# A change to a kernel

A Trainium2 kernel in Tile for eight cores. Each change is traced through the code before it is run; then its result is given, and at the end why.

## The inputs

From the reference program:

~~~python
kernel_name = 'mk_audio_tower_d1_tok_audfeat2048_r4_b63ad5'
~~~

The reference program's inputs, by name, type and shape, before any split over the cores:

~~~text
x: bfloat16 [128, 375, 64]
L0_tok_W: bfloat16 [1024, 512]
L0_tok_b: bfloat16 [512]
L0_tok_g1: bfloat16 [1024]
L0_tok_b1: bfloat16 [1024]
L0_tok_g2: bfloat16 [512]
L0_tok_b2: bfloat16 [512]
L0_attn_Wq: bfloat16 [512, 16, 128]
L0_attn_Wk: bfloat16 [512, 4, 128]
L0_attn_Wv: bfloat16 [512, 4, 128]
L0_attn_Wo: bfloat16 [2048, 512]
L0_ffn_gate_w: bfloat16 [512, 8]
L0_ffn_w1: bfloat16 [8, 512, 448]
L0_ffn_w2: bfloat16 [8, 448, 512]
L0_ffn_w3: bfloat16 [8, 512, 448]
L0_ffn_sw1: bfloat16 [512, 448]
L0_ffn_sw2: bfloat16 [448, 512]
L0_ffn_sw3: bfloat16 [512, 448]
L0_ffn_expert_bias: bfloat16 [8]
~~~

## The kernel

This version passes the check below.

~~~python
from contextlib import ExitStack
from concourse import mybir
import concourse.bass as bass
from concourse.masks import make_identity
from concourse.replica_groups import get_cc_xor_peer_info
F32 = mybir.dt.float32
F32R = mybir.dt.float32r
I32 = mybir.dt.int32
ET = mybir.EngineType
BF = mybir.dt.bfloat16
ACT = mybir.ActivationFunctionType
ALU = mybir.AluOpType
AX = mybir.AxisListType
NB = 16
NP = 23
NT = NB * NP
TS = [(0, 128), (128, 128), (256, 112)]
H, G, D = 16, 4, 128
E, HID = 8, 448
KB = 1024
EW = 3584 + 2048
def input_shard_spec():
    return {"x": (("core_a", "core_b", "hbm"), None, None)}
def kernel(tc, ins, outs):
    nc = tc.nc
    out = outs[0]
    x = ins["x"]
    with tc.sbuf_pool(name="wexp", bufs=1) as o1, tc.sbuf_pool(name="ovB", bufs=1) as ob, \
         tc.sbuf_pool(name="ovC", bufs=1) as oc, \
         tc.sbuf_pool(name="wts", bufs=1) as wp, tc.sbuf_pool(name="act", bufs=1) as ap, \
         tc.sbuf_pool(name="tmp", bufs=2) as tp:
        nc.scalar.preload_act_table_set("natural_log_exp_and_others")
        ident = wp.tile([128, 128], BF, name="ident")
        make_identity(nc, ident[:])
        xt = [o1.tile([128, 1024], BF, name=f"xt{i}", offset=2 * KB * i) for i in range(3)]
        wtok = o1.tile([128, 8, 512], BF, name="wtok", offset=6 * KB)
        wr = o1.tile([128, 8, 512], F32R, name="wr", offset=14 * KB)
        xT = o1.tile([128, 8, NT], F32R, name="xT", offset=30 * KB)
        def load_x(q, i, row, b0, nb, p0, np_):
            src = x[b0:b0 + nb, p0 * 16:(p0 + np_) * 16, :].rearrange("b (p i) f -> b p (i f)", i=16)
            dst = xt[i][row:row + nb * np_, :]
            if nb == 1:
                q.dma_start(out=dst, in_=src[0])
            else:
                q.dma_start(out=dst.rearrange("(b p) f -> b p f", p=np_), in_=src)
        vecs = wp.tile([16, 128], BF, name="vecs")
        brow = wp.tile([1, 512], BF, name="brow")
        pieces = []
        for b in range(NB):
            t0 = b * NP
            while t0 < (b + 1) * NP:
                i = t0 // 128
                t1 = min((b + 1) * NP, (i + 1) * 128)
                pieces.append((i, t0 - i * 128, b, 1, t0 - b * NP, t1 - t0))
                t0 = t1
        nc.sync.dma_start(out=vecs[0:8, :], in_=ins["L0_tok_g1"].rearrange("(k p) -> k p", p=128))
        nc.scalar.dma_start(out=vecs[8:16, :], in_=ins["L0_tok_b1"].rearrange("(k p) -> k p", p=128))
        wsrc = ins["L0_tok_W"].rearrange("(k p) h -> p k h", p=128)
        qs = [nc.sync, nc.scalar]
        for j in range(4):
            load_x(qs[j % 2], *pieces[j])
        for j in range(4, 12):
            load_x(nc.gpsimd, *pieces[j])
        for j in range(4):
            qs[j % 2].dma_start(out=wtok[:, 2 * j:2 * j + 2, :], in_=wsrc[:, 2 * j:2 * j + 2, :])
        for j in range(12, len(pieces)):
            load_x(qs[j % 2], *pieces[j])
        nc.scalar.dma_start(out=brow[:], in_=ins["L0_tok_b"].rearrange("(o h) -> o h", o=1))
        bc = o1.tile([128, 2, 512], BF, name="bc", offset=42 * KB)
        for j, nm in enumerate(["L0_tok_g2", "L0_tok_b2"]):
            nc.gpsimd.dma_start(out=bc[:, j, :], in_=ins[nm][:].partition_broadcast(128))
        ebias = wp.tile([128, 8], BF, name="ebias")
        nc.gpsimd.dma_start(out=ebias[:], in_=ins["L0_ffn_expert_bias"][:].partition_broadcast(128))
        wk = ob.tile([128, 4, 512], BF, name="wk", offset=0)
        nc.sync.dma_start(out=wk[:], in_=ins["L0_attn_Wk"].rearrange("(k p) h d -> p k (h d)", p=128))
        wv = ob.tile([128, 4, 512], BF, name="wv", offset=4 * KB)
        nc.sync.dma_start(out=wv[:], in_=ins["L0_attn_Wv"].rearrange("(k p) h d -> p k (h d)", p=128))
        wq = [oc.tile([128, 4, 512], BF, name=f"wq{g}", offset=4 * g * KB) for g in range(G)]
        qsrc = ins["L0_attn_Wq"].rearrange("(k p) h d -> p k (h d)", p=128)
        for g in range(G):
            nc.sync.dma_start(out=wq[g][:], in_=qsrc[:, :, g * 512:(g + 1) * 512])
        wo = [ob.tile([128, 4, 512], BF, name=f"wo{g}", offset=(8 + 4 * g) * KB) for g in range(G)]
        osrc = ins["L0_attn_Wo"].rearrange("(h p) c -> p h c", p=128)
        for g in range(G):
            nc.sync.dma_start(out=wo[g][:], in_=osrc[:, 4 * g:4 * g + 4, :])
        wg = wp.tile([128, 4, 8], BF, name="wg")
        nc.sync.dma_start(out=wg[:], in_=ins["L0_ffn_gate_w"].rearrange("(k p) e -> p k e", p=128))
        def load_ffn(t, s1, s3, s2):
            a = t[:, 0:3584].rearrange("p (k c) -> p k c", k=4)
            c = t[:, 3584:EW].rearrange("p (k c) -> p k c", k=4)
            s1 = s1.rearrange("(k p) h -> p k h", p=128)
            s3 = s3.rearrange("(k p) h -> p k h", p=128)
            nc.sync.dma_start(out=a[:, :, 0:384], in_=s1[:, :, 0:384])
            nc.sync.dma_start(out=a[:, :, 512:896], in_=s3[:, :, 0:384])
            nc.sync.dma_start(out=a[:, :, 384:448], in_=s3[:, :, 384:448])
            nc.sync.dma_start(out=a[:, :, 448:512], in_=s1[:, :, 384:448])
            nc.sync.dma_start(out=c[:, 0:3, :], in_=s2[0:384, :].rearrange("(k p) c -> p k c", p=128))
            nc.sync.dma_start(out=c[0:64, 3, :], in_=s2[384:448, :])
        wsh = wp.tile([128, EW], BF, name="wsh")
        load_ffn(wsh[:], ins["L0_ffn_sw1"], ins["L0_ffn_sw3"], ins["L0_ffn_sw2"])
        identF = wp.tile([128, 128], F32, name="identF")
        nc.vector.tensor_copy(identF[:], ident[:])
        ones = wp.tile([128, 128], BF, name="ones")
        nc.vector.memset(ones[:], 1.0)
        eps6 = wp.tile([128, 1], F32, name="eps6")
        nc.vector.memset(eps6[:], 1e-6)
        eps5 = wp.tile([128, 1], F32, name="eps5")
        nc.vector.memset(eps5[:], 1e-5)
        lnsc = wp.tile([128, 1], F32, name="lnsc")
        nc.vector.memset(lnsc[:], -0.5 * 4.852030263919617)
        iota8 = wp.tile([128, 3, 8], F32, name="iota8")
        nc.gpsimd.iota(iota8[:], pattern=[[0, 3], [1, 8]], base=0, channel_multiplier=0,
                       allow_small_or_imprecise_dtypes=True)
        wgr = wp.tile([128, 4, 8], F32R, name="wgr")
        tri = wp.tile([128, 128], BF, name="tri")
        nc.gpsimd.memset(tri[:], 1.0)
        nc.gpsimd.affine_select(tri[:], tri[:], pattern=[[1, 128]], compare_op=ALU.is_gt, fill=0.0, base=0,
                                channel_multiplier=-1)
        ones8 = wp.tile([128, 8], F32, name="ones8")
        nc.vector.memset(ones8[:], 1.0)
        slotid = wp.tile([128, 6], F32, name="slotid")
        nc.gpsimd.iota(slotid[:], pattern=[[128, 6]], base=0, channel_multiplier=1, allow_small_or_imprecise_dtypes=True)
        rsel = wp.tile([2, 2, 128], F32, name="rsel")
        nc.vector.tensor_copy(rsel[:], identF[0:2, 0:2].unsqueeze(2).to_broadcast([2, 2, 128]))
        def rstd_of(var, eps, P, nm):
            r = tp.tile([128, 1], F32, name="rs_" + nm, tag="rstd", bufs=6)
            nc.scalar.activation(r[:P], var, ACT.Ln, bias=eps[:P])
            nc.scalar.activation(r[:P], r[:P], ACT.Exp, scale=-0.5)
            return r
        def stats(src_chunks, P):
            nch = len(src_chunks)
            st = tp.tile([128, nch, 6], F32, name="st", tag=f"st{nch}", bufs=3)
            for j, s in enumerate(src_chunks):
                nc.vector.bn_stats(st[:P, j, :], s)
            mv = tp.tile([128, 2], F32, name="mv", tag="mv", bufs=6)
            nc.vector.bn_aggr(mv[:P], st[:P])
            return mv
        def neg_mean_rstd(mv, r, P):
            nb = tp.tile([128, 1], F32, name="nb", tag="nb", bufs=4)
            nc.vector.tensor_scalar(nb[:P], mv[:P, 0:1], r[:P], -1.0, ALU.mult, ALU.mult)
            return nb
        h1 = [ap.tile([128, 512], F32, name=f"h1_{i}") for i in range(3)]
        OC = 16 * KB
        xqT = oc.tile([128, 4, NT], BF, name="xqT", offset=OC)
        xqP = oc.tile([128, 4, NB, 32], BF, name="xqP", offset=OC + 3 * KB)
        kT = oc.tile([128, G, NT], BF, name="kT", offset=OC + 7 * KB)
        vt = oc.tile([128, 4, 512], BF, name="vt", offset=OC + 10 * KB)
        PB = 55 * KB
        oT = oc.tile([128, H, NT], BF, name="oT", offset=OC + 14 * KB)
        nc.gpsimd.memset(xqP[:], 0.0)
        gb = wp.tile([128, 16], F32, name="gb")
        gbr = wp.tile([128, 8, 2], F32R, name="gbr")
        pick1 = wp.tile([1, 2], BF, name="pick1")
        nc.vector.memset(pick1[:], 0.0)
        nc.vector.memset(pick1[:, 1:2], 1.0)
        cs = o1.tile([2, 512], F32R, name="cs", offset=47 * KB)
        with tc.psum_pool(name="ps1", bufs=1) as pp:
            mstack = ExitStack()
            mstack.enter_context(tc.manual_schedule(engines={ET.PE, ET.DVE, ET.Activation}))
            warm = o1.tile([128, 512], BF, name="warm", offset=60 * KB)
            nc.vector.memset(warm[:], 0.0)
            pwm = pp.tile([128, 512], F32, name="pwm", tag="mm", bufs=3)
            for j in range(10):
                nc.tensor.matmul(pwm[:], warm[:, 0:128], warm[:], start=True, stop=True)
            pv_ = pp.tile([128, 16], BF, name="pvec", tag="sm", bufs=2)
            nc.tensor.transpose(pv_[:], vecs[:], ident[0:16, 0:16])
            nc.vector.tensor_copy(gb[:], pv_[:])
            nc.vector.tensor_copy(gbr[:], pv_[:].rearrange("p (t k) -> p k t", t=2))
            mx_, ep_ = {}, {}
            def emit_xt(i):
                t0, P = TS[i]
                for q in range(2):
                    ptr = pp.tile([128, 4, 128], BF, name="ptr", tag="tr", bufs=2)
                    for k in range(4):
                        nc.tensor.transpose(ptr[:, k, :P], xt[i][:P, (4 * q + k) * 128:(4 * q + k + 1) * 128], ident[:P, :P])
                    for k in range(4):
                        kk = 4 * q + k
                        if k % 2:
                            nc.scalar.activation(xT[:, kk, t0:t0 + P], ptr[:, k, :P], ACT.Copy, scale=gb[:, kk:kk + 1])
                        else:
                            nc.vector.tensor_scalar_mul(xT[:, kk, t0:t0 + P], ptr[:, k, :P], gb[:, kk:kk + 1])
            def emit_stats(i):
                t0, P = TS[i]
                mv = stats([xt[i][:P, 0:512], xt[i][:P, 512:1024]], P)
                ms = tp.tile([128, 2], F32, name="ms", tag="ms", bufs=3)
                nc.vector.tensor_scalar_mul(ms[:P, 0:1], mv[:P, 0:1], -1.0)
                nc.scalar.activation(ms[:P, 1:2], mv[:P, 1:2], ACT.Ln, bias=eps6[:P])
                nc.scalar.activation(ms[:P, 1:2], ms[:P, 1:2], ACT.Exp, scale=0.5)
                epb = tp.tile([128, 1], F32, name="epb", tag="epb", bufs=3)
                nc.vector.tensor_scalar(epb[:P], mv[:P, 1:2], 1e-6, 1e-6, ALU.add, ALU.mult)
                ep_[i] = epb
                mx_[i] = ms
            def emit_al(i):
                t0, P = TS[i]
                pm = pp.tile([2, 128], F32, name="pm", tag="sm", bufs=2)
                nc.tensor.transpose(pm[:, :P], mx_[i][:P, :], identF[:P, :P])
                al = tp.tile([2, 128], F32R, name="al", tag="al", bufs=3)
                nc.vector.tensor_copy(al[:, :P], pm[:, :P])
                mx_[i] = al
            def conv(k):
                if k % 2:
                    nc.scalar.copy(wr[:, k, :], wtok[:, k, :])
                else:
                    nc.vector.tensor_copy(wr[:, k, :], wtok[:, k, :])
            pcs = pp.tile([2, 512], F32, name="pcs", tag="cs", bufs=1)
            pw = [pp.tile([128, 512], F32, name=f"ps{i}", tag="mm", bufs=3) for i in range(3)]
            def mm_tok(i, k):
                t0, P = TS[i]
                nc.tensor.matmul(pw[i][:P], xT[:, k, t0:t0 + P], wr[:, k, :], start=(k == 0), stop=False)
            def aug(i):
                t0, P = TS[i]
                nc.tensor.matmul(pw[i][:P], mx_[i][:, :P], cs[:], start=False, stop=True)
            emit_xt(0)
            for k in range(4):
                conv(k)
            emit_xt(1)
            for k in range(4, 8):
                conv(k)
            for k in range(8):
                nc.tensor.matmul(pcs[:], gbr[:, k, :], wr[:, k, :], start=(k == 0), stop=False)
                mm_tok(0, k)
            nc.tensor.matmul(pcs[:], pick1[:], brow[:], start=False, stop=True)
            emit_stats(0)
            emit_xt(2)
            nc.scalar.copy(cs[:], pcs[:])
            emit_al(0)
            for k in range(2):
                mm_tok(1, k)
            aug(0)
            emit_stats(1)
            emit_al(1)
            for k in range(2, 8):
                mm_tok(1, k)
            aug(1)
            emit_stats(2)
            emit_al(2)
            for k in range(8):
                mm_tok(2, k)
            aug(2)
            mvs, rr, xqs = {}, {}, {}
            def st_a(i):
                t0, P = TS[i]
                mv = stats([pw[i][:P]], P)
                r = tp.tile([128, 1], F32, name="rs_b", tag="rstd", bufs=6)
                nc.scalar.activation(r[:P], mv[:P, 1:2], ACT.Ln, bias=ep_[i][:P])
                nc.scalar.activation(r[:P], r[:P], ACT.Exp, scale=-0.5)
                mvs[i], rr[i] = mv, r
            def st_b(i):
                t0, P = TS[i]
                hh = o1.tile([128, 512], F32, name=f"hh{i}", offset=(51 + 2 * i) * KB)
                nc.vector.scalar_tensor_tensor(hh[:P], pw[i][:P], mvs[i][:P, 0:1], bc[:P, 0, :], ALU.subtract, ALU.mult)
                nc.vector.scalar_tensor_tensor(h1[i][:P], hh[:P], rr[i][:P], bc[:P, 1, :], ALU.mult, ALU.add)
                mv = stats([h1[i][:P]], P)
                rr[i] = rstd_of(mv[:P, 1:2], eps5, P, "c")
                mvs[i] = mv
            def st_n(i):
                t0, P = TS[i]
                xq = o1.tile([128, 512], BF, name=f"xq{i}", offset=(57 + i) * KB)
                nc.vector.tensor_scalar(xq[:P], h1[i][:P], mvs[i][:P, 0:1], rr[i][:P], ALU.subtract, ALU.mult)
                pt2 = pp.tile([128, 4, 128], BF, name="pt2", tag="tr", bufs=2)
                for k in range(4):
                    nc.tensor.transpose(pt2[:, k, :P], xq[:P, k * 128:(k + 1) * 128], ident[:P, :P])
                nc.scalar.copy(xqT[:, :, t0:t0 + P], pt2[:, :, :P])
            st_a(0)
            st_b(0)
            st_a(1)
            st_n(0)
            st_b(1)
            st_a(2)
            st_n(1)
            st_b(2)
            st_n(2)
            mstack.close()
        h2 = h1
        xfT = oc.tile([128, 4, NT], BF, name="xfT", offset=0)
        xfB = oc.tile([128, 3, 512], BF, name="xfB", offset=9 * KB)
        xfR = oc.tile([128, 4, NT], F32R, name="xfR", offset=3 * KB)
        with tc.psum_pool(name="ps2", bufs=1) as pp:
            def mm_bank():
                return pp.tile([128, 512], F32, name="mmb", tag="mm", bufs=4)
            nc.vector.tensor_copy(xqP[:, :, :, 0:NP], xqT[:].rearrange("p k (b t) -> p k b t", t=NP))
            ks, pks_ = [], []
            for g in range(G):
                pk = mm_bank()
                pks_.append(pk)
                for k in range(4):
                    nc.tensor.matmul(pk[:, :256], wk[:, k, g * 128:(g + 1) * 128], xqT[:, k, :256],
                                     start=(k == 0), stop=(k == 3))
            for g in range(G):
                pk = pks_[g]
                for k in range(4):
                    nc.tensor.matmul(pk[:, 256:NT], wk[:, k, g * 128:(g + 1) * 128], xqT[:, k, 256:NT],
                                     start=(k == 0), stop=(k == 3))
                kr = o1.tile([128, NT], BF, name=f"kr{g}", offset=60 * KB + g * 736)
                nc.vector.tensor_copy(kr[:], pk[:, :NT])
                ksq = o1.tile([128, NT], BF, name=f"ksq{g}", offset=63 * KB + g * 736)
                nc.scalar.activation(ksq[:], pk[:, :NT], ACT.Square)
                ks.append((kr, ksq))
            prob = [o1.tile([92, NB, 32], BF, name=f"prob{g}", offset=PB + g * KB) for g in range(G)]
            for g in range(G):
                nc.gpsimd.memset(prob[g][:], 0.0)
            wx = {}
            def load_expert(e):
                wx[e] = o1.tile([128, EW], BF, name=f"wx{e}", offset=11 * e * KB)
                nc.gpsimd.memset(wx[e][64:128, EW - 512:EW], 0.0)
                load_ffn(wx[e][:], ins["L0_ffn_w1"][e], ins["L0_ffn_w3"][e], ins["L0_ffn_w2"][e])
            for e in (6, 7, 0, 1, 2, 3, 4):
                load_expert(e)
            def emit_k2(g):
                kr, ksq = ks[g]
                pks = pp.tile([128, 512], F32, name="pks", tag="S", bufs=1)
                nc.tensor.matmul(pks[:, :NT], ones[:], ksq[:], start=True, stop=True)
                rk = tp.tile([128, NT], F32, name="rk", tag="rk", bufs=2)
                nc.scalar.activation(rk[:], pks[:, :NT], ACT.Ln, bias=eps6[:], scale=1.0 / 128)
                nc.scalar.activation(rk[:], rk[:], ACT.Exp, scale=-0.5)
                nc.vector.tensor_mul(kT[:, g, :], kr[:], rk[:])
            def emit_v(bb):
                pvv = mm_bank()
                for k in range(4):
                    nc.tensor.matmul(pvv[:], xqP[:, k, 4 * bb:4 * bb + 4, :], wv[:, k, :], start=(k == 0), stop=(k == 3))
                nc.scalar.copy(vt[:, bb, :], pvv[:])
            st_ = {}
            def emit_q(g):
                qT = tp.tile([128, NB, 4, NP], BF, name="qT", tag="qT")
                qsq = tp.tile([128, NB, 4, NP], BF, name="qsq", tag="qsq")
                for hh_ in range(4):
                    pq = mm_bank()
                    for k in range(4):
                        nc.tensor.matmul(pq[:, :NT], wq[g][:, k, hh_ * 128:(hh_ + 1) * 128], xqT[:, k, :NT],
                                         start=(k == 0), stop=(k == 3))
                    pqv = pq[:, :NT].rearrange("p (b t) -> p b t", t=NP)
                    if hh_ % 2 == 0:
                        nc.vector.tensor_copy(qT[:, :, hh_, :], pqv)
                    else:
                        nc.scalar.copy(qT[:, :, hh_, :], pqv)
                nc.vector.tensor_mul(qsq[:], qT[:], qT[:])
                st_["q", g] = (qT, qsq)
            def emit_s(g):
                qT, qsq = st_["q", g]
                pS = pp.tile([92, 512], F32, name="pS", tag="S", bufs=1)
                S = pS[:, 0:NT].rearrange("p (b t) -> p b t", t=NP)
                pr = pS[:, NT:NT + NB]
                for b in range(NB):
                    nc.tensor.matmul(S[:, b, :], qT[:, b], kT[:, g, b * NP:(b + 1) * NP],
                                     start=True, stop=True)
                for b in range(NB):
                    nc.tensor.matmul(pr[:, b:b + 1], qsq[:, b], ones[:, 0:1], start=True, stop=True)
                rq = tp.tile([92, NB], F32, name="rq", tag="rq")
                nc.scalar.activation(rq[:], pr, ACT.Ln, bias=eps6[:92], scale=1.0 / 128)
                nc.scalar.activation(rq[:], rq[:], ACT.Exp, bias=lnsc[:92], scale=-0.5)
                mx = tp.tile([92, NB], F32, name="mx", tag="mx")
                nc.vector.reduce_max(mx[:], S, axis=AX.X)
                sc = tp.tile([92, NB, NP], F32, name="sc", tag="sc")
                nc.vector.tensor_sub(sc[:], S, mx[:].unsqueeze(2).to_broadcast([92, NB, NP]))
                nc.vector.tensor_mul(sc[:], sc[:], rq[:].unsqueeze(2).to_broadcast([92, NB, NP]))
                nc.scalar.activation(sc[:], sc[:], ACT.Exp)
                st_["s", g] = sc
            def emit_p(g):
                sc = st_["s", g]
                sm = tp.tile([92, NB], F32, name="sm", tag="sm")
                nc.vector.reduce_sum(sm[:], sc[:], axis=AX.X)
                nc.vector.reciprocal(sm[:], sm[:])
                nc.vector.tensor_mul(prob[g][:, :, 0:NP], sc[:], sm[:].unsqueeze(2).to_broadcast([92, NB, NP]))
            def emit_t(g):
                pT = pp.tile([128, 4, 92], BF, name="pT", tag="mm", bufs=4)
                for bb in range(4):
                    nc.tensor.transpose(pT[:, bb, :], prob[g][:, 4 * bb:4 * bb + 4, :], ident[:92, :92])
                PT = tp.tile([128, 4, 92], BF, name="PT", tag="PT")
                nc.vector.tensor_copy(PT[:], pT[:])
                st_["t", g] = PT
            def emit_pv(g):
                PT = st_["t", g]
                for j in range(4):
                    po = mm_bank()
                    for bb in range(4):
                        nc.tensor.matmul(po[:, bb * 92:(bb + 1) * 92],
                                         vt[32 * j:32 * j + NP, bb, g * 128:(g + 1) * 128],
                                         PT[32 * j:32 * j + NP, bb, :], start=True, stop=True)
                    dst = oT[:, 4 * g:4 * g + 4, :].rearrange("p h (bb j t) -> p j bb h t", j=4, t=NP)[:, j]
                    src = po[:, :NT].rearrange("p (bb h t) -> p bb h t", h=4, t=NP)
                    if j % 2:
                        nc.scalar.copy(dst, src)
                    else:
                        nc.vector.tensor_copy(dst, src)
            nc.gpsimd.memset(xfB[96:128, 2, :], 0.0)
            pso = [pp.tile([128, 512], F32, name=f"pso{i}", tag=f"wo{i}", bufs=1) for i in range(3)]
            def emit_res(i):
                t0, P = TS[i]
                nc.tensor.matmul(pso[i][:P], identF[:P, :P], h1[i][:P], start=True, stop=False)
            def emit_wo(g, i):
                t0, P = TS[i]
                for h in range(4 * g, 4 * g + 4):
                    nc.tensor.matmul(pso[i][:P], oT[:, h, t0:t0 + P], wo[g][:, h % 4, :], start=False, stop=(h == H - 1))
            emit_k2(0)
            emit_q(0)
            emit_k2(1)
            emit_v(0)
            emit_v(1)
            emit_k2(2)
            emit_v(2)
            emit_v(3)
            emit_k2(3)
            emit_s(0)
            emit_q(1)
            emit_p(0)
            emit_s(1)
            emit_t(0)
            emit_q(2)
            emit_pv(0)
            emit_p(1)
            emit_s(2)
            emit_t(1)
            emit_q(3)
            emit_pv(1)
            emit_p(2)
            emit_s(3)
            for i in range(3):
                emit_res(i)
            emit_t(2)
            emit_wo(0, 0)
            emit_wo(1, 0)
            emit_pv(2)
            emit_p(3)
            emit_wo(0, 1)
            emit_wo(1, 1)
            emit_wo(2, 0)
            emit_t(3)
            emit_wo(2, 1)
            emit_pv(3)
            emit_wo(0, 2)
            mstack = ExitStack()
            mstack.enter_context(tc.manual_schedule(engines={ET.PE, ET.DVE, ET.Activation}))
            emit_wo(3, 0)
            emit_wo(3, 1)
            mvs, rr, xfs = {}, {}, {}
            def ln_a(i):
                t0, P = TS[i]
                mvs[i] = stats([pso[i][:P]], P)
                rr[i] = rstd_of(mvs[i][:P, 1:2], eps5, P, "d")
            def ln_b(i):
                t0, P = TS[i]
                xf = tp.tile([128, 512], F32, name="xf", tag="hh", bufs=2)
                nc.vector.tensor_scalar(xf[:P], pso[i][:P], mvs[i][:P, 0:1], rr[i][:P], ALU.subtract, ALU.mult)
                nc.gpsimd.tensor_copy(xfB[:P, i, :], xf[:P])
                xfs[i] = xf
            def ln_t(i):
                t0, P = TS[i]
                xf = xfs[i]
                pt2 = mm_bank()
                p4 = pt2[:].rearrange("p (k t) -> p k t", k=4)
                for k in range(4):
                    nc.tensor.transpose(p4[:, k, :P], xf[:P, k * 128:(k + 1) * 128], identF[:P, :P])
                nc.scalar.copy(xfR[:, :, t0:t0 + P], p4[:, :, :P])
                nc.vector.tensor_copy(xfT[:, :, t0:t0 + P], p4[:, :, :P])
            ln_a(0)
            emit_wo(1, 2)
            ln_a(1)
            ln_b(0)
            emit_wo(2, 2)
            emit_wo(3, 2)
            ln_t(0)
            ln_b(1)
            ln_a(2)
            ln_t(1)
            ln_b(2)
            ln_t(2)
            for i, (t0, P) in enumerate(TS):
                nc.scalar.copy(h2[i][:P], pso[i][:P])
            mstack.close()
        load_expert(5)
        nc.vector.tensor_copy(wgr[:], wg[:])
        lg = ap.tile([128, 3, 8], F32, name="lg")
        nc.vector.memset(lg[:], 0.0)
        mine = oc.tile([128, 3, 512], BF, name="mine", offset=12 * KB)
        nc.gpsimd.memset(mine[96:128, 2, :], 0.0)
        every = ob.tile([128, 8, 3, 512], BF, name="every", offset=0)
        s12b = oc.tile([128, 2, NT], F32, name="s12b", offset=3 * KB)
        iota1 = oc.tile([128, NT], F32, name="iota1", offset=6 * KB)
        hS = oc.tile([128, 4, NT], BF, name="hS", offset=OC)
        slF = [oc.tile([128, 4, NT], BF, name=f"slF{i}", offset=OC + (3 + 3 * i) * KB) for i in range(2)]
        bbF = [oc.tile([128, 4, NT], BF, name=f"bbF{i}", offset=OC + (9 + 3 * i) * KB) for i in range(2)]
        yTc = oc.tile([128, 4, 2 * NT + NT], BF, name="yTc", offset=OC + 15 * KB)
        with tc.psum_pool(name="ps4", bufs=1) as pp:
            def mm_bank():
                return pp.tile([128, 512], F32, name="mmc", tag="mm", bufs=5)
            for t in slF + bbF:
                nc.gpsimd.memset(t[:], 0.0)
            nc.gpsimd.iota(iota1[:], pattern=[[1, NT]], base=1, channel_multiplier=0, allow_small_or_imprecise_dtypes=True)
            ytb = [pp.tile([128, 512], F32, name=f"ytb{i}") for i in range(2)]
            for t in ytb:
                nc.vector.memset(t[:, 256:NT], 0.0)
            def shared_mm(c0, c1):
                n = c1 - c0
                a = wsh[:, 0:3584].rearrange("p (k c) -> p k c", k=4)
                banks = []
                for j, col in enumerate((0, 512, 128, 640, 256, 768, 384)):
                    pw = ytb[j - 5] if j >= 5 else mm_bank()
                    for k in range(4):
                        nc.tensor.matmul(pw[:, :n], a[:, k, col:col + 128], xfT[:, k, c0:c1], start=(k == 0), stop=(k == 3))
                    banks.append(pw)
                return banks
            def shared_act(banks, c0, c1):
                n = c1 - c0
                for m in range(4):
                    sl = slF[m % 2]
                    pa = banks[2 * m]
                    if m < 3:
                        pg = banks[2 * m + 1]
                        nc.scalar.activation(sl[:, m, c0:c1], pa[:, :n], ACT.Silu)
                        nc.vector.tensor_mul(hS[:, m, c0:c1], sl[:, m, c0:c1], pg[:, :n])
                    else:
                        nc.scalar.activation(sl[0:64, m, c0:c1], pa[64:128, :n], ACT.Silu)
                        nc.vector.tensor_mul(hS[0:64, m, c0:c1], sl[0:64, m, c0:c1], pa[0:64, :n])
            def shared_out(i):
                t0, P = TS[i]
                c = wsh[:, 3584:EW].rearrange("p (k c) -> p k c", k=4)
                py = mm_bank()
                for k in range(4):
                    hi = 64 if k == 3 else 128
                    nc.tensor.matmul(py[:P], hS[0:hi, k, t0:t0 + P], c[0:hi, k, :], start=(k == 0), stop=(k == 3))
                nc.vector.tensor_add(h2[i][:P], py[:P], h2[i][:P])
            pl = pp.tile([128, 3, 8], F32, name="pl", tag="pl")
            for i, (t0, P) in enumerate(TS):
                for k in range(4):
                    nc.tensor.matmul(pl[:P, i, :], xfR[:, k, t0:t0 + P], wgr[:, k, :], start=(k == 0), stop=(k == 3))
                nc.vector.tensor_copy(lg[:P, i, :], pl[:P, i, :])
                if i == 1:
                    bk1 = shared_mm(0, 256)
            def sm_tile(nm, w=8):
                return tp.tile([128, 3, w], F32, name=nm, tag=nm, bufs=1)
            def b8(t):
                return t[:].to_broadcast([128, 3, 8])
            nm = sm_tile("nm", 1)
            nc.vector.tensor_reduce(nm[:], lg[:], axis=AX.X, op=ALU.max)
            se = sm_tile("se")
            nc.vector.tensor_sub(se[:], lg[:], b8(nm))
            nc.scalar.activation(se[:], se[:], ACT.Exp)
            shared_act(bk1, 0, 256)
            bk2 = shared_mm(256, NT)
            ssum = sm_tile("ssum", 1)
            nc.vector.reduce_sum(ssum[:], se[:], axis=AX.X)
            nc.vector.reciprocal(ssum[:], ssum[:])
            nc.vector.tensor_mul(se[:], se[:], b8(ssum))
            sb_ = sm_tile("sb_")
            nc.vector.tensor_add(sb_[:], se[:], ebias[:].unsqueeze(1).to_broadcast([128, 3, 8]))
            picks = []
            for rnd in range(2):
                m = sm_tile(f"m{rnd}", 1)
                nc.vector.tensor_reduce(m[:], sb_[:], axis=AX.X, op=ALU.max)
                eq = sm_tile(f"eq{rnd}")
                nc.vector.tensor_tensor(eq[:], sb_[:], b8(m), ALU.is_lt)
                nc.vector.scalar_tensor_tensor(eq[:], eq[:], 16.0, iota8[:], ALU.mult, ALU.add)
                ix = sm_tile(f"ix{rnd}", 1)
                nc.vector.tensor_reduce(ix[:], eq[:], axis=AX.X, op=ALU.min)
                oh = sm_tile(f"oh{rnd}")
                nc.vector.tensor_tensor(oh[:], iota8[:], b8(ix), ALU.is_equal)
                picks.append(oh)
                if rnd == 0:
                    nc.vector.scalar_tensor_tensor(sb_[:], oh[:], -1e30, sb_[:], ALU.mult, ALU.add)
            msk = tp.tile([128, 3, 8], BF, name="msk", tag="msk", bufs=1)
            nc.vector.tensor_add(msk[:], picks[0][:], picks[1][:])
            shared_act(bk2, 256, NT)
            pos = pp.tile([128, 4, 8], F32, name="pos", tag="pl")
            for i, (t0, P) in enumerate(TS):
                nc.tensor.matmul(pos[:, 3, :], ones[:P, :], msk[:P, i, :], start=(i == 0), stop=(i == 2))
            for i, (t0, P) in enumerate(TS):
                for j in range(i + 1):
                    Pj = TS[j][1]
                    lt = tri if i == j else ones
                    nc.tensor.matmul(pos[:P, i, :], lt[:Pj, :P], msk[:Pj, j, :], start=(j == 0), stop=(j == i))
            cnt = tp.tile([128, 8], F32, name="cnt", tag="cnt", bufs=1)
            nc.vector.tensor_copy(cnt[:], pos[:, 3, :])
            ci = tp.tile([128, 16], I32, name="ci", tag="ci", bufs=1)
            nc.vector.tensor_scalar(ci[:, 0:8], cnt[:], 1.0, None, ALU.max)
            tpos = sm_tile("tpos")
            nc.vector.memset(tpos[:], 0.0)
            for i, (t0, P) in enumerate(TS):
                nc.vector.scalar_tensor_tensor(tpos[:P, i, :], pos[:P, i, :], 1.0, msk[:P, i, :], ALU.add, ALU.mult)
            base = tp.tile([128, 8], F32, name="base", tag="base", bufs=1)
            nc.vector.tensor_tensor_scan(base[:], ones8[:], cnt[:], 0.0, ALU.mult, ALU.add)
            nc.vector.tensor_sub(base[:], base[:], cnt[:])
            nc.vector.tensor_copy(ci[:, 8:16], base[:])
            ok = "counts of one core's 368 tokens"
            _, nv = nc.values_load_multi_w_load_instructions(
                ci[0:1, 0:8], engines=(ET.PE, ET.Activation, ET.DVE), min_val=1, max_val=NT,
                skip_runtime_bounds_check_because=ok)
            _, bv = nc.values_load_multi_w_load_instructions(
                ci[0:1, 8:16], engines=(ET.Activation, ET.DVE), min_val=0, max_val=2 * NT,
                skip_runtime_bounds_check_because=ok)
            have = set()
            def dyn(eng, a, e):
                if (eng.engine, e) not in have:
                    have.add((eng.engine, e))
                    eng.move_shape([eng.shape_register(e)], [[(1, nv[e])]])
                return a.shape_from_register(eng.shape_register(e))
            Ps, xss, hts = {}, {}, {}
            for i in range(3):
                shared_out(i)
            def emit_P(e):
                Pe = tp.tile([128, 3, NT], BF, name="Pe", tag="hh", bufs=2)
                eng = nc.vector
                for i, (t0, P) in enumerate(TS):
                    o_, i_ = Pe[:, i, :], iota1[:]
                    if e > 0:
                        o_, i_ = dyn(eng, o_, e), dyn(eng, i_, e)
                    eng.tensor_scalar(o_, i_, tpos[:, i, e:e + 1], se[:, i, e:e + 1], ALU.is_equal, ALU.mult)
                Ps[e] = Pe
            def emit_gather(e):
                Pe = Ps[e]
                xs = tp.tile([128, 4, NT], BF, name="xs", tag="qT")
                for c in range(4):
                    pgx = mm_bank()
                    for i, (t0, P) in enumerate(TS):
                        nc.tensor.matmul(dyn(nc.tensor, pgx[:, :NT], e), xfB[:, i, c * 128:(c + 1) * 128],
                                         dyn(nc.tensor, Pe[:, i, :], e), start=(i == 0), stop=(i == 2))
                    nc.scalar.activation(dyn(nc.scalar, xs[:, c, :], e), dyn(nc.scalar, pgx[:, :NT], e), ACT.Copy)
                xss[e] = xs
            def emit_in(e, m):
                xs = xss[e]
                a = wx[e][:, 0:3584].rearrange("p (k c) -> p k c", k=4)
                sl, bb = slF[e % 2], bbF[e % 2]
                pa = mm_bank()
                cols = [(pa, m * 128)]
                if m < 3:
                    pg = mm_bank()
                    cols.append((pg, 512 + m * 128))
                for pw, c0 in cols:
                    for k in range(4):
                        nc.tensor.matmul(dyn(nc.tensor, pw[:, :NT], e), a[:, k, c0:c0 + 128],
                                         dyn(nc.tensor, xs[:, k, :], e), start=(k == 0), stop=(k == 3))
                if m < 3:
                    nc.scalar.activation(dyn(nc.scalar, sl[:, m, :], e), dyn(nc.scalar, pa[:, :NT], e), ACT.Silu)
                    nc.vector.tensor_copy(dyn(nc.vector, bb[:, m, :], e), dyn(nc.vector, pg[:, :NT], e))
                else:
                    nc.scalar.activation(dyn(nc.scalar, sl[0:64, m, :], e), dyn(nc.scalar, pa[64:128, :NT], e), ACT.Silu)
                    nc.vector.tensor_copy(dyn(nc.vector, bb[0:64, m, :], e), dyn(nc.vector, pa[0:64, :NT], e))
                if m == 0:
                    hts[e] = tp.tile([128, 4, NT], BF, name="ht", tag="qsq")
                if m % 2:
                    nc.vector.tensor_mul(hts[e][:, m - 1:m + 1, :], sl[:, m - 1:m + 1, :], bb[:, m - 1:m + 1, :])
            def emit_out(e, c):
                ht = hts[e]
                c2 = wx[e][:, 3584:EW].rearrange("p (k c) -> p k c", k=4)
                yb = ytb[c % 2]
                for k in range(4):
                    nc.tensor.matmul(dyn(nc.tensor, yb[:, :NT], e), c2[:, k, c * 128:(c + 1) * 128],
                                     dyn(nc.tensor, ht[:, k, :], e), start=(k == 0), stop=(k == 3))
                if c == 3:
                    nc.vector.tensor_copy(yTc[:, c, bass.ds(bv[e], NT)], yb[:, :NT])
                else:
                    nc.scalar.copy(yTc[:, c, bass.ds(bv[e], NT)], yb[:, :NT])
            emit_P(0)
            emit_P(1)
            emit_gather(0)
            emit_gather(1)
            sa = sm_tile("sa")
            nc.vector.memset(sa[:], 0.0)
            for i, (t0, P) in enumerate(TS):
                nc.vector.tensor_add(sa[:P, i, :], pos[:P, i, :], base[:P])
            s12 = tp.tile([128, 2, 3], F32, name="s12", tag="s12", bufs=1)
            for r in range(2):
                nc.vector.tensor_mul(picks[r][:], picks[r][:], sa[:])
                nc.vector.reduce_sum(s12[:, r, :], picks[r][:], axis=AX.X)
            psT = pp.tile([2, NT], F32, name="psT", tag="pl")
            for i, (t0, P) in enumerate(TS):
                nc.tensor.transpose(psT[:, t0:t0 + P], s12[:P, :, i], identF[:P, :P])
            s12T = tp.tile([2, NT], F32, name="s12T", tag="sc")
            nc.vector.tensor_copy(s12T[:], psT[:])
            for r in range(2):
                pb = mm_bank()
                nc.tensor.matmul(pb[:, :NT], rsel[:, r, :], s12T[:], start=True, stop=True)
                nc.vector.tensor_copy(s12b[:, r, :], pb[:, :NT])
            PT = []
            for s_ in range(6):
                t1 = tp.tile([128, NT], BF, name="t1", tag="PTa", bufs=2)
                nc.gpsimd.tensor_scalar(t1[:], s12b[:, 0, :], slotid[:, s_:s_ + 1], None, ALU.is_equal)
                t2 = tp.tile([128, NT], BF, name="t2", tag="PTb", bufs=6)
                nc.gpsimd.tensor_scalar(t2[:], s12b[:, 1, :], slotid[:, s_:s_ + 1], None, ALU.is_equal)
                nc.gpsimd.tensor_add(t2[:], t2[:], t1[:])
                PT.append(t2)
            for e in range(E):
                if e + 2 < E:
                    emit_P(e + 2)
                for m in range(4):
                    emit_in(e, m)
                    if e >= 1 and m >= 1:
                        emit_out(e - 1, m - 1)
                if e + 2 < E:
                    emit_gather(e + 2)
                if e >= 1:
                    emit_out(e - 1, 3)
            for c in range(4):
                emit_out(E - 1, c)
            ysl = oc.tile([128, 6, 512], BF, name="ysl", offset=0)
            SW = [128] * 5 + [2 * NT - 640]
            for s_ in range(6):
                w = SW[s_]
                pt = pp.tile([128, 512], BF, name="pty", tag="mm", bufs=5)
                for c in range(4):
                    nc.tensor.transpose(pt[:w, c * 128:(c + 1) * 128], yTc[:, c, s_ * 128:s_ * 128 + w], ident[:])
                if s_ % 2:
                    nc.scalar.copy(ysl[:w, s_, :], pt[:w])
                else:
                    nc.vector.tensor_copy(ysl[:w, s_, :], pt[:w])
            for i, (t0, P) in enumerate(TS):
                py = mm_bank()
                for s_ in range(6):
                    w = SW[s_]
                    nc.tensor.matmul(py[:P], PT[s_][:w, t0:t0 + P], ysl[:w, s_, :], start=(s_ == 0), stop=(s_ == 5))
                nc.vector.tensor_add(mine[:P, i, :], py[:P], h2[i][:P])
        of = out.rearrange("(r b) p c -> r (b p) c", r=8)
        with tc.collective(replica_groups=[list(range(8))], shared_outs=[every[:]], sems=3) as cc:
            for arm in tc.SwitchCoreId([ET.Pool, ET.SP]):
                rank = arm.logical % 8
                if rank != 0:
                    info = get_cc_xor_peer_info(arm.logical, rank, node_id_4=arm.node_id_4)
                    for i, (t0, P) in enumerate(TS):
                        cc.remote_dma(every[:, rank, i, :], mine[:, i, :], remote_sem=cc.sems[i],
                                      pid=info.peer_pid, routing_id=info.peer_routing_id,
                                      dma_engine_mask=info.peer_dma_mask)
                else:
                    cc.wait_entry_barrier(synchronizes=[every[:]])
                    need = sum(bin(get_cc_xor_peer_info(arm.logical + r, r, node_id_4=arm.node_id_4).peer_dma_mask).count("1")
                               for r in range(1, 8))
                    for i, (t0, P) in enumerate(TS):
                        nc.sync.dma_start(out=of[0, t0:t0 + P, :], in_=mine[:P, i, :])
                        cc.wait_inc(cc.sems[i], need, acquire=[every[:, :, i, :]])
                        nc.sync.dma_start(out=of[1:8, t0:t0 + P, :].rearrange("r p c -> p r c"), in_=every[:P, 1:8, i, :])
~~~

## The check

Each version is built for the chip and then run in the instruction-level simulator with its race detector on. The run must end, and the outputs must be finite and agree with the reference within bounds. A version can fail by a data race, a semaphore race, a deadlock, NaN or inf, wrong values, a read of memory that it has not written, or a refusal by the build. The simulator fills memory that was never written with NaN and refuses most reads of bytes that still belong to an earlier tile. Tile gives a tile its slot at its first write; tiles of one tag take their slots in the order in which the code first writes them, while other ready work may be reordered; a deadlock over slots is found when the kernel is built.

## Change 1, to the kernel above

~~~diff
--- before.py
+++ after.py
@@ -62,10 +62,10 @@
         for j in range(4, 12):
             load_x(nc.gpsimd, *pieces[j])
         for j in range(4):
-            qs[j % 2].dma_start(out=wtok[:, 2 * j:2 * j + 2, :], in_=wsrc[:, 2 * j:2 * j + 2, :])
+            (nc.scalar if j == 1 else nc.sync).dma_start(out=wtok[:, 2 * j:2 * j + 2, :], in_=wsrc[:, 2 * j:2 * j + 2, :])
         for j in range(12, len(pieces)):
-            load_x(qs[j % 2], *pieces[j])
-        nc.scalar.dma_start(out=brow[:], in_=ins["L0_tok_b"].rearrange("(o h) -> o h", o=1))
+            load_x(nc.sync, *pieces[j])
+        nc.gpsimd.dma_start(out=brow[:], in_=ins["L0_tok_b"].rearrange("(o h) -> o h", o=1))
         bc = o1.tile([128, 2, 512], BF, name="bc", offset=42 * KB)
         for j, nm in enumerate(["L0_tok_g2", "L0_tok_b2"]):
             nc.gpsimd.dma_start(out=bc[:, j, :], in_=ins[nm][:].partition_broadcast(128))
@@ -121,7 +121,7 @@
         slotid = wp.tile([128, 6], F32, name="slotid")
         nc.gpsimd.iota(slotid[:], pattern=[[128, 6]], base=0, channel_multiplier=1, allow_small_or_imprecise_dtypes=True)
         rsel = wp.tile([2, 2, 128], F32, name="rsel")
-        nc.vector.tensor_copy(rsel[:], identF[0:2, 0:2].unsqueeze(2).to_broadcast([2, 2, 128]))
+        nc.gpsimd.tensor_copy(rsel[:], identF[0:2, 0:2].unsqueeze(2).to_broadcast([2, 2, 128]))
         def rstd_of(var, eps, P, nm):
             r = tp.tile([128, 1], F32, name="rs_" + nm, tag="rstd", bufs=6)
             nc.scalar.activation(r[:P], var, ACT.Ln, bias=eps[:P])
@@ -147,9 +147,8 @@
         vt = oc.tile([128, 4, 512], BF, name="vt", offset=OC + 10 * KB)
         PB = 55 * KB
         oT = oc.tile([128, H, NT], BF, name="oT", offset=OC + 14 * KB)
-        nc.gpsimd.memset(xqP[:], 0.0)
         gb = wp.tile([128, 16], F32, name="gb")
-        gbr = wp.tile([128, 8, 2], F32R, name="gbr")
+        gbr = wp.tile([128, 8, 2], BF, name="gbr")
         pick1 = wp.tile([1, 2], BF, name="pick1")
         nc.vector.memset(pick1[:], 0.0)
         nc.vector.memset(pick1[:, 1:2], 1.0)
@@ -162,7 +161,7 @@
             pwm = pp.tile([128, 512], F32, name="pwm", tag="mm", bufs=3)
             for j in range(10):
                 nc.tensor.matmul(pwm[:], warm[:, 0:128], warm[:], start=True, stop=True)
-            pv_ = pp.tile([128, 16], BF, name="pvec", tag="sm", bufs=2)
+            pv_ = pp.tile([128, 16], BF, name="pvec", tag="sm", bufs=1)
             nc.tensor.transpose(pv_[:], vecs[:], ident[0:16, 0:16])
             nc.vector.tensor_copy(gb[:], pv_[:])
             nc.vector.tensor_copy(gbr[:], pv_[:].rearrange("p (t k) -> p k t", t=2))
@@ -170,15 +169,13 @@
             def emit_xt(i):
                 t0, P = TS[i]
                 for q in range(2):
-                    ptr = pp.tile([128, 4, 128], BF, name="ptr", tag="tr", bufs=2)
+                    ptr = pp.tile([128, 4, 128], BF, name="ptr", tag="tr", bufs=3)
                     for k in range(4):
                         nc.tensor.transpose(ptr[:, k, :P], xt[i][:P, (4 * q + k) * 128:(4 * q + k + 1) * 128], ident[:P, :P])
-                    for k in range(4):
-                        kk = 4 * q + k
-                        if k % 2:
-                            nc.scalar.activation(xT[:, kk, t0:t0 + P], ptr[:, k, :P], ACT.Copy, scale=gb[:, kk:kk + 1])
-                        else:
-                            nc.vector.tensor_scalar_mul(xT[:, kk, t0:t0 + P], ptr[:, k, :P], gb[:, kk:kk + 1])
+                    if q:
+                        nc.scalar.copy(xT[:, 4:8, t0:t0 + P], ptr[:, :, :P])
+                    else:
+                        nc.vector.tensor_copy(xT[:, 0:4, t0:t0 + P], ptr[:, :, :P])
             def emit_stats(i):
                 t0, P = TS[i]
                 mv = stats([xt[i][:P, 0:512], xt[i][:P, 512:1024]], P)
@@ -192,16 +189,18 @@
                 mx_[i] = ms
             def emit_al(i):
                 t0, P = TS[i]
-                pm = pp.tile([2, 128], F32, name="pm", tag="sm", bufs=2)
+                pm = pp.tile([2, 128], F32, name="pm", tag="sm", bufs=1)
                 nc.tensor.transpose(pm[:, :P], mx_[i][:P, :], identF[:P, :P])
                 al = tp.tile([2, 128], F32R, name="al", tag="al", bufs=3)
                 nc.vector.tensor_copy(al[:, :P], pm[:, :P])
                 mx_[i] = al
             def conv(k):
-                if k % 2:
-                    nc.scalar.copy(wr[:, k, :], wtok[:, k, :])
+                if k in (1, 4, 7):
+                    nc.scalar.activation(wr[:, k, :], wtok[:, k, :], ACT.Copy, scale=gb[:, k:k + 1])
+                elif k in (2, 5):
+                    nc.gpsimd.tensor_scalar(wr[:, k, :], wtok[:, k, :], gb[:, k:k + 1], None, ALU.mult)
                 else:
-                    nc.vector.tensor_copy(wr[:, k, :], wtok[:, k, :])
+                    nc.vector.tensor_scalar_mul(wr[:, k, :], wtok[:, k, :], gb[:, k:k + 1])
             pcs = pp.tile([2, 512], F32, name="pcs", tag="cs", bufs=1)
             pw = [pp.tile([128, 512], F32, name=f"ps{i}", tag="mm", bufs=3) for i in range(3)]
             def mm_tok(i, k):
@@ -211,31 +210,33 @@
                 t0, P = TS[i]
                 nc.tensor.matmul(pw[i][:P], mx_[i][:, :P], cs[:], start=False, stop=True)
             emit_xt(0)
-            for k in range(4):
-                conv(k)
+            emit_stats(0)
+            conv(0)
+            conv(1)
             emit_xt(1)
+            conv(2)
+            conv(3)
+            emit_al(0)
             for k in range(4, 8):
                 conv(k)
+            emit_xt(2)
             for k in range(8):
-                nc.tensor.matmul(pcs[:], gbr[:, k, :], wr[:, k, :], start=(k == 0), stop=False)
+                nc.tensor.matmul(pcs[:], gbr[:, k, :], wtok[:, k, :], start=(k == 0), stop=False)
                 mm_tok(0, k)
             nc.tensor.matmul(pcs[:], pick1[:], brow[:], start=False, stop=True)
-            emit_stats(0)
-            emit_xt(2)
             nc.scalar.copy(cs[:], pcs[:])
-            emit_al(0)
-            for k in range(2):
-                mm_tok(1, k)
+            emit_stats(1)
+            mm_tok(1, 0)
+            mm_tok(1, 1)
             aug(0)
-            emit_stats(1)
-            emit_al(1)
             for k in range(2, 8):
                 mm_tok(1, k)
+            emit_al(1)
             aug(1)
             emit_stats(2)
-            emit_al(2)
             for k in range(8):
                 mm_tok(2, k)
+            emit_al(2)
             aug(2)
             mvs, rr, xqs = {}, {}, {}
             def st_a(i):
@@ -247,9 +248,16 @@
                 mvs[i], rr[i] = mv, r
             def st_b(i):
                 t0, P = TS[i]
+                nb = neg_mean_rstd(mvs[i], rr[i], P)
                 hh = o1.tile([128, 512], F32, name=f"hh{i}", offset=(51 + 2 * i) * KB)
-                nc.vector.scalar_tensor_tensor(hh[:P], pw[i][:P], mvs[i][:P, 0:1], bc[:P, 0, :], ALU.subtract, ALU.mult)
-                nc.vector.scalar_tensor_tensor(h1[i][:P], hh[:P], rr[i][:P], bc[:P, 1, :], ALU.mult, ALU.add)
+                nc.scalar.activation(hh[:P], pw[i][:P], ACT.Identity, bias=nb[:P], scale=rr[i][:P])
+                if i == 1:
+                    nc.vector.tensor_mul(hh[:P], hh[:P], bc[:P, 0, :])
+                else:
+                    nc.gpsimd.tensor_mul(hh[:P], hh[:P], bc[:P, 0, :])
+                nc.gpsimd.tensor_add(h1[i][:P], hh[:P], bc[:P, 1, :])
+            def st_c(i):
+                t0, P = TS[i]
                 mv = stats([h1[i][:P]], P)
                 rr[i] = rstd_of(mv[:P, 1:2], eps5, P, "c")
                 mvs[i] = mv
@@ -257,18 +265,21 @@
                 t0, P = TS[i]
                 xq = o1.tile([128, 512], BF, name=f"xq{i}", offset=(57 + i) * KB)
                 nc.vector.tensor_scalar(xq[:P], h1[i][:P], mvs[i][:P, 0:1], rr[i][:P], ALU.subtract, ALU.mult)
-                pt2 = pp.tile([128, 4, 128], BF, name="pt2", tag="tr", bufs=2)
+                pt2 = pp.tile([128, 4, 128], BF, name="pt2", tag="tr", bufs=3)
                 for k in range(4):
                     nc.tensor.transpose(pt2[:, k, :P], xq[:P, k * 128:(k + 1) * 128], ident[:P, :P])
                 nc.scalar.copy(xqT[:, :, t0:t0 + P], pt2[:, :, :P])
             st_a(0)
             st_b(0)
             st_a(1)
+            st_b(1)
+            st_c(0)
             st_n(0)
-            st_b(1)
             st_a(2)
+            st_b(2)
+            st_c(1)
             st_n(1)
-            st_b(2)
+            st_c(2)
             st_n(2)
             mstack.close()
         h2 = h1
@@ -278,6 +289,7 @@
         with tc.psum_pool(name="ps2", bufs=1) as pp:
             def mm_bank():
                 return pp.tile([128, 512], F32, name="mmb", tag="mm", bufs=4)
+            nc.gpsimd.memset(xqP[:, :, :, NP:32], 0.0)
             nc.vector.tensor_copy(xqP[:, :, :, 0:NP], xqT[:].rearrange("p k (b t) -> p k b t", t=NP))
             ks, pks_ = [], []
             for g in range(G):
@@ -430,6 +442,7 @@
             emit_wo(0, 2)
             mstack = ExitStack()
             mstack.enter_context(tc.manual_schedule(engines={ET.PE, ET.DVE, ET.Activation}))
+            nc.vector.tensor_copy(wgr[:], wg[:])
             emit_wo(3, 0)
             emit_wo(3, 1)
             mvs, rr, xfs = {}, {}, {}
@@ -468,7 +481,6 @@
                 nc.scalar.copy(h2[i][:P], pso[i][:P])
             mstack.close()
         load_expert(5)
-        nc.vector.tensor_copy(wgr[:], wg[:])
         lg = ap.tile([128, 3, 8], F32, name="lg")
         nc.vector.memset(lg[:], 0.0)
         mine = oc.tile([128, 3, 512], BF, name="mine", offset=12 * KB)
~~~

### Trace

1. The diff, hunk by hunk.
 - Loads: `wtok` pieces, late `pieces` and `brow` change issuing queue.
 - `rsel` copy moves from DVE to Pool.
 - Full `xqP` memset is removed; `gbr` goes from F32R to BF.
 - PSUM tags in ps1: "sm" 2 to 1, "tr" 2 to 3.
 - `emit_xt` becomes a plain copy, one engine per `ptr` bank; `conv` takes the scale `gb`, with k=2,5 on Pool.
 - `pcs` reads `wtok` rather than `wr`; stats, al and mm order is rearranged.
 - `st_b` is split into `st_b`/`st_c`, with ACT Identity and Pool ops and the tag "nb" in use.
 - `xqP` padding memset moves into ps2; `wgr` copy moves earlier.

2. Loads. The bytes written by each DMA are the same. `(nc.scalar if j == 1 else nc.sync)` covers j=0..3 and so `wtok` k=0..7. `brow` is SBUF [1,512], plain, and legal on the Pool queue. Its reader, `nc.tensor.matmul(pcs[:], pick1[:], brow[:], ...)`, is a tracked dependency in Tile. Changing a queue moves no byte and removes no edge.

3. Is `rsel` legal on Pool? `identF[0:2, 0:2]` is SBUF, written by DVE, and the output is SBUF. No PSUM is involved, which is the one memory the Trainium skill's PSUM page denies GpSimd. Both sides use partitions 0-1, so no core reads another core's partitions. Closed.

4. PSUM banks in ps1: mm 3, tr 3, sm 1, cs 1, total 8 of 8; formerly 3+2+2+1, also 8. First writes on mm: `pwm`, ps0, ps1, ps2. The fourth takes `pwm`'s slot, whose ten matmuls have no later reader. It fits.

5. Can the single "sm" slot deadlock under the manual order of PE, DVE and Activation? Writes in order: `pv_`, pm0, pm1, pm2. `pv_` is freed by the `gb` and `gbr` copies, the first of these DVE operations. PE reaches pm0 after xt(0) and xt(1). pm0 needs `ms`, whose DVE and ACT writes stand in `emit_stats(0)`, right after xt(0). The `al` copy on DVE frees pm0 before pm1, which comes after mm_tok(1,7). Each wait points to an earlier instruction.

6. "tr" with three slots: xt0q0, xt0q1, xt1q0, then xt1q1 takes the first. That slot is freed by DVE's `tensor_copy(xT[:, 0:4, ...])` for i=0, issued before stats(0). xt2q0 needs xt0q1, freed by the ACT copy; xt2q1 needs xt1q0, freed by the DVE copy after conv(0). No DVE or ACT operation ahead of these waits on a later PE transpose: conv needs only `wtok` and `gb`. `pt2` tiles follow in the same tag after all `xT` copies. No cycle.

7. Is the algebra kept? Formerly xT = g·x and wr = W; now xT = x and wr = g·W, and `gb[:, k:k + 1]` is column k of the g half (vecs rows 0..7). The partition of `wtok[:, k]` is the feature k·128+p, which matches. `pcs` formerly used gbr with unscaled `wr`; if it still used `wr`, g would count twice. It now reads `wtok`, so row 0 = Σ gW and row 1 = Σ bW + brow: unchanged. `gbr` in BF holds values that came from BF `vecs`, so nothing is lost, and both operands are BF. For k=0,1,2,...,7 the conv branches are DVE, ACT, Pool, DVE, ACT, Pool, DVE, ACT; all eight are written before PE reads them.

8. Pool conv: `nc.gpsimd.tensor_scalar(wr..., wtok..., gb..., None, ALU.mult)` has SBUF inputs, an fp32 pointer scalar and an F32R output of 4 bytes. The same form of operation appears at `t1`, there with a BF output. No PSUM operand; partitions are core-local. An ACT Copy with pointer scale is also an existing form.

9. Order of aug. aug(0) reads `mx_[0]`, replaced with `al` by emit_al(0), already traced, and `cs`, copied after pcs stops. aug(1) follows emit_al(1); aug(2) follows emit_al(2). For ACT, `cs` copy precedes stats(1), and PE's pcs group does not depend on stats(1). Groups pw0 and pcs interleave, but in different banks, so one `first_mm` clears nothing of the other.

10. st_b. nb = mean·r·(-1), with mean and r from st_a(i); `mvs[i]` and `rr[i]` are overwritten only in st_c(i), which comes after st_b(i) for each i. hh = pw·r + nb = (pw−mean)·r; times bc[0], plus bc[1]: the old formula reassociated. The PSUM operand stays on ACT; Pool sees hh, bc and h1 only, all SBUF. The ScalarE page of the Trainium skill has cheap functions such as copy and identity in every set, so Identity needs no uncertain function.

11. Deadlock in the tail? DVE order: bn a0, nb0, bn a1, nb1, hh1 mul, bn c0, xq0, and so on. bn c0 waits for Pool's add of h1[0], which waits for ACT identity 0, which waits for nb0. ACT's n0 copy waits for PE, which waits for xq0, which needs c0's Exp, earlier on ACT. mv is written 9 times over 6 slots: the 7th (a2) takes stats(0)'s slot, long read; the 9th takes stats(2)'s, read by `ms` and `epb` already. rstd has six tiles for six slots before the "d" set. Closed.

12. `xqP` padding. Pool writes columns 23..31, DVE writes 0..22; `emit_v` reads all 32. 23+9 = 32 on all 16 batches and 4 chunks, so no NaN byte remains. The bytes do not overlap, and the `vt` padding rows are still finite.

13. Space, because it is tight. o1 90112, ob 24576, oc 42496 (oT end), wp about 15456, ap 6240, tp about 33536 including nb 4×32 = 128. Sum 212416 against about 212,800, leaving about 400. Net growth is 128−32 = 96 bytes. It fits by this sum.

14. `wgr` copied inside the manual block: `wg` arrives by DMA early, and the reader in ps4 is later. Offset reuse: prob0 at 55 KB overlays hh2, whose last reader is Pool's add; `wx` overlays `wtok` and `wr`, released after PE. Tile's releases count the new readers, pcs included.

15. Weighing: no fault is found. The riskiest new access is `pcs` reading `wtok` while `wr` carries g, closed by the line `nc.tensor.matmul(pcs[:], gbr[:, k, :], wtok[:, k, :], ...)`. Residual doubt lies in the narrow space margin and the F32R output on Pool. The forecast is a pass.

Verdict before the run: it passes the check (chance of passing: 88 in 100).

### Result

The version passed the check.

## Why change 1 passed

A near version read memory that it had not written, or went out of bounds:

~~~text
concourse.bass_interp.WorkerFailure: Worker process crashed during simulation: 1 (exit code 1), 2 (exit code 1), 3 (exit code 1), 4 (exit code 1), 5 (exit code 1), 6 (exit code 1), 7 (exit code 1), 8 (exit code 1)
Worker 1 raised RuntimeError: Attempt to read data for sbuf tensor identF_174 (id: 29) accessed memory that's uninitialized
(The other workers' errors are in this exception's `raised`, and on stderr.)
~~~

From that version to this one:

~~~diff
--- before.py
+++ after.py
@@ -46,17 +46,24 @@
         vecs = wp.tile([16, 128], BF, name="vecs")
         brow = wp.tile([1, 512], BF, name="brow")
+        pieces = []
+        for b in range(NB):
+            t0 = b * NP
+            while t0 < (b + 1) * NP:
+                i = t0 // 128
+                t1 = min((b + 1) * NP, (i + 1) * 128)
+                pieces.append((i, t0 - i * 128, b, 1, t0 - b * NP, t1 - t0))
+                t0 = t1
         nc.sync.dma_start(out=vecs[0:8, :], in_=ins["L0_tok_g1"].rearrange("(k p) -> k p", p=128))
         nc.scalar.dma_start(out=vecs[8:16, :], in_=ins["L0_tok_b1"].rearrange("(k p) -> k p", p=128))
         wsrc = ins["L0_tok_W"].rearrange("(k p) h -> p k h", p=128)
-        load_x(nc.sync, 0, 0, 0, 5, 0, NP)
-        load_x(nc.scalar, 0, 115, 5, 1, 0, 13)
-        nc.sync.dma_start(out=wtok[:, 0:2, :], in_=wsrc[:, 0:2, :])
-        load_x(nc.scalar, 1, 0, 5, 1, 13, 10)
-        load_x(nc.sync, 1, 10, 6, 5, 0, NP)
-        load_x(nc.scalar, 1, 125, 11, 1, 0, 3)
-        for j in range(1, 4):
-            nc.sync.dma_start(out=wtok[:, 2 * j:2 * j + 2, :], in_=wsrc[:, 2 * j:2 * j + 2, :])
-        load_x(nc.sync, 2, 0, 11, 1, 3, 20)
-        load_x(nc.sync, 2, 20, 12, 4, 0, NP)
+        qs = [nc.sync, nc.scalar]
+        for j in range(4):
+            load_x(qs[j % 2], *pieces[j])
+        for j in range(4, 12):
+            load_x(nc.gpsimd, *pieces[j])
+        for j in range(4):
+            (nc.scalar if j == 1 else nc.sync).dma_start(out=wtok[:, 2 * j:2 * j + 2, :], in_=wsrc[:, 2 * j:2 * j + 2, :])
+        for j in range(12, len(pieces)):
+            load_x(nc.sync, *pieces[j])
         nc.gpsimd.dma_start(out=brow[:], in_=ins["L0_tok_b"].rearrange("(o h) -> o h", o=1))
         bc = o1.tile([128, 2, 512], BF, name="bc", offset=42 * KB)
@@ -93,4 +100,5 @@
         load_ffn(wsh[:], ins["L0_ffn_sw1"], ins["L0_ffn_sw3"], ins["L0_ffn_sw2"])
         identF = wp.tile([128, 128], F32, name="identF")
+        nc.vector.tensor_copy(identF[:], ident[:])
         ones = wp.tile([128, 128], BF, name="ones")
         nc.vector.memset(ones[:], 1.0)
@@ -149,5 +157,4 @@
             mstack = ExitStack()
             mstack.enter_context(tc.manual_schedule(engines={ET.PE, ET.DVE, ET.Activation}))
-            nc.vector.tensor_copy(identF[:], ident[:])
             warm = o1.tile([128, 512], BF, name="warm", offset=60 * KB)
             nc.vector.memset(warm[:], 0.0)
~~~

The easiest place to break is the moved `rsel` copy. It now runs on Pool and reads `identF`, so `identF` must be written by an earlier-traced instruction. Here `nc.vector.tensor_copy(identF[:], ident[:])` stands directly after the tile's declaration, ahead of `nc.gpsimd.tensor_copy(rsel[:], identF[0:2, 0:2]...)`. Tile follows accesses in the order the code traces them, so the Pool read becomes a read-after-write on the DVE copy and gets a semaphore.

The near version has that copy only after `mstack.enter_context(...)`, below the `rsel` read. The read then has no earlier writer and no wait. Its message, uninitialized data in `identF_174`, names this tensor; it gives no instruction, but the `rsel` copy is the only read of `identF` that the code traces ahead of that write. The rule comes from the code's trace order and the message together.

The other risks close in the code. `pcs` takes unscaled `wtok` with `gbr` while `wr` carries `gb`, so g counts once. The `xqP` padding memset covers columns 23..31 beside the copy to 0..22. The "sm" slot is released by copies that stand earlier on DVE.

On a chip. No chip run of this version is shown, and a pass in the simulator leaves that open.

The trace in hindsight. The forecast was right, but step 3 passed over the deciding point: it says only that `identF` is "written by DVE" and never sets that write before the new Pool read. Step 15 names `pcs` as riskiest; that access is sound, but the near run points to `identF`.

Step 11's "mv is written 9 times over 6 slots" is right for the ps1 block: `stats` runs three times each in `emit_stats`, `st_a` and `st_c`, and after the three of `emit_stats` the order a0, a1, c0, a2 makes a2 the 7th. `ln_a` adds three tiles to the same tag later, in ps2. The result settles the doubts on space and the F32R Pool output.

To carry over. When a read of a constant tile moves to another engine, or that tile's writer moves, check that the writing line is traced before the first reading line; Tile orders a read only behind writes that precede it.
